# A change to a kernel

A Trainium2 kernel in raw Bass. Each change is traced through the code before it is run; then its result is given, and at the end why.

## The inputs

From the reference program:

~~~python
kernel_name = 'mk_decoder_preln_d1_seqx_r4_0f9587'
~~~

The reference program's inputs, by name, type and shape:

~~~text
x: float32 [4, 512, 512]
ctx_512: float32 [4, 512, 128]
L0_attn_wq_w: float32 [512, 512]
L0_attn_wq_b: float32 [512]
L0_attn_wk_w: float32 [512, 128]
L0_attn_wk_b: float32 [128]
L0_attn_wv_w: float32 [512, 128]
L0_attn_wv_b: float32 [128]
L0_attn_o_w: float32 [512, 512]
L0_attn_o_b: float32 [512]
L0_xattn_W: float32 [1, 256]
L0_xattn_b: float32 [1]
L0_ffn_gate_w: float32 [8, 512]
L0_ffn_w1: float32 [8, 512, 704]
L0_ffn_w2: float32 [8, 352, 512]
L0_ffn_sw1: float32 [352, 512]
L0_ffn_sw2: float32 [352, 512]
L0_ffn_sw3: float32 [512, 352]
~~~

## The kernel

This version passes the check below. Parts that the changes do not touch are left out, as marked.

~~~python
from contextlib import ExitStack
import concourse.bass as bass
from concourse import mybir
F32 = mybir.dt.float32
F16 = mybir.dt.float16
BF16 = mybir.dt.bfloat16
I32 = mybir.dt.int32
U32 = mybir.dt.uint32
ALU = mybir.AluOpType
ACT = mybir.ActivationFunctionType
AX = mybir.AxisListType
B, T, D = 4, 512, 512
P = 128
NT = T // P
KC = D // P
HEADS, KVH, DK = 16, 4, 32
REP = HEADS // KVH
CTX = 128
NE, FF = 8, 352
TOK = B * T
TT = TOK // P
RT = (2 * TOK + NE * (P - 1)) // P
ST = TT // 2
FCH = [(0, 128), (128, 128), (256, 96)]
W1N = KC * 2 * FF
W2N = len(FCH) * D
WN = 2 * (W1N + W2N)
WSCALE = 256.0
EPS = 1e-5
MAGIC = 0x5F3759DF
NEWTON = 13
N_LN = 2 + NEWTON
N_ROPE = 4 * 5
N_AFTER = 2 * N_LN + 2 + NT
SLAB = 3
ARENA = 9552
NPAR = 8
PAIRS = KVH * NT * 2
CHUNK = [4, 0, 1, 2, 3]
PROJ_BANK = [6, 7, 6, 7, 6]
V_BANK = [7, 6]
GROUP_BANK = [4, 6, 4, 6]
OUT_BANK = [5, 7, 5, 7]
ROW_BANK = [0, 2, 6]
XT_BANK = [6, 7, 0, 1]
NQKV = D + 2 * P
def wait_apart(eng, sem, value, carrier):
    eng.wait_ge(sem, value)
    if not isinstance(value, int):
        eng.sem_inc(carrier, 1)
class Chain:
    def __init__(self, eng, sem, base=0):
        self.eng, self.sem, self.base, self.n = eng, sem, base, 0
    def link(self, ins, carrier=None):
        self.n += 1
        ins.then_inc(self.sem, 1)
        if carrier is None:
            self.eng.wait_ge(self.sem, self.base + self.n)
        else:
            wait_apart(self.eng, self.sem, self.base + self.n, carrier)
def decoder_kernel(nc, x, ctx, wq, wk, wv, bqk, bv, wo, bo, wi, wj, b_x, gate, w1, w2, cosT, sinT,
# ... lines 62 to 65 left out
    SC = float(DK) ** -0.5
    with ExitStack() as stack:
        def sb(name, shape, dt):
            return stack.enter_context(nc.sbuf_tensor(name, shape, dt))
        def sem(name):
            return stack.enter_context(nc.semaphore(name))
        W = sb("W", [P, (NE + 1) * WN], F16)
        ident = sb("ident", [P, P], F32)
        stage = sb("stage", [P, W1N + W2N], F32)
# ... lines 75 to 77 left out
        def take(where, n):
            o = used[where]
            used[where] = o + n
            assert used[where] <= ((NE + 1) * WN // 2 if where == "w" else ARENA), (where, used)
            return (Wf if where == "w" else arena)[:, o:o + n]
        def take16(where, n):
            return take(where, n // 2).bitcast(F16)
# ... lines 85 to 95 left out
        cos_sb = take("w", T)
        sin_sb = take("w", T)
        th = take("w", NT * T).rearrange("p (t m) -> p t m", t=NT)
        wo_stage = th
        Qst = take16("w", HEADS * T).rearrange("p (h t) -> p h t", h=HEADS)
        qk_hi = take16("w", 5 * T).rearrange("p (c t) -> p c t", c=5)
        qk_lo = take16("w", 5 * T).rearrange("p (c t) -> p c t", c=5)
        ctx_sb = take("w", NT * CTX).rearrange("p (t d) -> p t d", t=NT)
        ctxT = take("w", T)
# ... lines 105 to 107 left out
        V = take("w", NT * P).rearrange("p (t d) -> p t d", t=NT)
        ones32 = take("w", DK)
        mk = take("w", P // 2).bitcast(BF16)
        identb = take("w", P // 2).bitcast(BF16)
# ... lines 112 to 115 left out
        stats = take("w", NT * 6).rearrange("p (t s) -> p t s", t=NT)
        mv = take("w", NT * 2).rearrange("p (t s) -> p t s", t=NT)
        stats2 = take("w", NT * 6).rearrange("p (t s) -> p t s", t=NT)
        mv2 = take("w", NT * 2).rearrange("p (t s) -> p t s", t=NT)
        nw = take("w", 16).rearrange("p (k t) -> p k t", k=4)
        nw2 = take("w", 16).rearrange("p (k t) -> p k t", k=4)
        sib = take("w", 4)
# ... lines 123 to 126 left out
        Kst = take16("a", KVH * T).rearrange("p (c t) -> p c t", c=KVH)
        qb = take("a", 2 * T).rearrange("p (s t) -> p s t", s=2)
        t1 = take("a", 2 * T).rearrange("p (s t) -> p s t", s=2)
        sh = take("a", T)
        rot = take("a", T)
        recip = rot
        Vn = sh.rearrange("p (t d) -> p t d", t=NT)
        zero = take("a", D)
        nm_hi = take16("a", T)
        nm_lo = take16("a", T)
        ps = stack.enter_context(nc.psum_tensor("ps", [P, 8, 512], F32))
# ... lines 138 to 146 left out
        stage_in = [sem("stage_in_w1"), sem("stage_in_w2")]
# ... lines 148 to 156 left out
        proj_ok = sem("proj_ok")
        qb_ok = sem("qb_ok")
        t1_ok = sem("t1_ok")
        rope_ok = sem("rope_ok")
        v_ok = sem("v_ok")
        ctxT_ps = sem("ctxT_ps")
# ... lines 163 to 185 left out
        whi_ok = sem("whi_ok")
        wlo_ok = sem("wlo_ok")
# ... lines 188 to 228 left out
        kones_ok = sem("kones_ok")
        v_waits = sem("v_waits")
        pool_waits = sem("pool_waits")
        mb_ok = sem("mb_ok")
        table_ok = sem("table_ok")
        ub = {"o": 0}
        def takeb(n):
            o = ub["o"]
            ub["o"] = o + n
            assert ub["o"] <= ARENA, ub["o"]
            return arena[:, o:o + n]
# ... lines 240 to 249 left out
        LG = lsr[:, 0:TT * NE].rearrange("p (t e) -> p t e", t=TT)
        sidx = lsr[:, TT * NE:2 * TT * NE].bitcast(U32).rearrange("p (t e) -> p t e", t=TT)
        R = lsr[:, 2 * TT * NE:].rearrange("p (t e) -> p t e", t=TT)
        cmt = lsr[:, 0:RT * NE].rearrange("p (i e) -> p i e", i=RT)
        srt = takeb(TT * 8).rearrange("p (t e) -> p t e", t=TT)
        EX = takeb(TT * NE).rearrange("p (t e) -> p t e", t=TT)
# ... lines 256 to 282 left out
        def static(v):
            return isinstance(v, int)
        def w_cols(off, o, n, rows_=P):
            return W[0:rows_, off + o:off + o + n] if static(off) else W[0:rows_, bass.ds(off + o, n)]
        def dram_rows(t_, base, n=P):
            return t_[base:base + n, :] if static(base) else t_[bass.ds(base, n), :]
        def pipeline(eng, base, n, step):
            loops = max(0, (n - 6) // 2) if n > ST else 0
            first = 4 if loops else 0
            for i in range(first):
                step(i, (i + base) % 2, i // 2)
            if loops:
                with eng.Fori(0, loops) as j:
                    step(j * 2 + 4, 0, j + 2)
                    step(j * 2 + 5, 1, j + 2)
            for i in range(first + 2 * loops, n + 2):
                step(i, (i + base) % 2, i // 2)
        def batches(eng, stage_fn):
            stage_fn(0)
            with eng.Fori(1, B - 2) as b:
                stage_fn(b)
            stage_fn(B - 2)
            stage_fn(B - 1)
        def has(b, ahead):
            return not static(b) or 0 <= b + ahead < B
        first_rows = -(-(WN // 2) // D)
# ... lines 309 to 312 left out
        def _(sp):
            def load_x(b):
                sp.wait_ge(xt_ok, b * NT)
                sp.dma_start(xb, dram_rows(x_rows, b * T, T).rearrange("(t p) d -> p t d", p=P)).then_inc(x_in, 16)
            def load_ctx(b):
                sp.wait_ge(ctxT_ps, b)
                sp.dma_start(ctx_sb, dram_rows(ctx_rows, b * T, T).rearrange("(t p) d -> p t d", p=P))\
                    .then_inc(ctx_ld, 16)
            def load_stacks(b):
                sp.wait_ge(pair_ok, 2 * PAIRS * b)
                sp.wait_ge(rope_ok, 5 * b + 1)
                for c in range(KVH):
                    k_hi, k_lo = qk_hi[32 * c:32 * c + 32, 4, :], qk_lo[32 * c:32 * c + 32, 4, :]
                    for at, src in ((0, k_hi), (32, k_hi), (64, k_lo)):
                        sp.dma_start(Kst[at:at + 32, c, :], src).then_inc(kst_in, 16)
                sp.wait_ge(rope_ok, 5 * b + 5)
                for r in range(REP):
                    q_hi, q_lo = qk_hi[32 * r:32 * r + 32, 0:4, :], qk_lo[32 * r:32 * r + 32, 0:4, :]
                    for at, src in ((0, q_hi), (32, q_lo), (64, q_hi)):
                        sp.dma_start(Qst[at:at + 32, r:HEADS:REP, :], src).then_inc(qst_in, 16)
            def load_negmax(b):
                sp.wait_ge(nmhi_ok, b + 1)
                sp.wait_ge(nmlo_ok, b + 1)
                sp.dma_start(Qst[96:97, :, :], nm_hi[0:HEADS, :]).then_inc(nm_in, 16)
                sp.dma_start(Qst[97:98, :, :], nm_lo[0:HEADS, :]).then_inc(nm_in, 16)
            def load_xr(b):
                sp.wait_ge(st_out, 16 * 2 * NT * b)
                sp.dma_start(xr, dram_rows(x_rows, b * T, T).rearrange("(t p) d -> p t d", p=P)).then_inc(xr_in, 16)
            def store_rows(b):
                for t in range(NT):
                    sp.wait_ge(x3_ok, NT * b + t + 1)
                    sp.dma_start(dram_rows(x3d, b * T + t * P), x2[:, t, :]).then_inc(st_out, 16)
                for t in range(NT):
                    sp.wait_ge(h3_ok, NT * b + t + 1)
                    sp.dma_start(dram_rows(h3d, b * T + t * P), xr[:, t, :]).then_inc(st_out, 16)
            load_x(0)
            for lo, n, src in ((0, D, wq), (D, P, wk), (D + P, P, wv)):
                sp.dma_start(wstage[:, :, lo:lo + n], src.rearrange("(k p) n -> p k n", p=P)).then_inc(wqkv_in, 16)
            for dst, src in ((bqk_sb[:, 0:5], bqk), (cos_sb, cosT), (sin_sb, sinT), (bv_sb, bv), (wj_sb, wj),
                             (wi_sb[:, 0:1], wi), (bx_sb[:, 0:1], b_x), (bo_sb, bo)):
                sp.dma_start(dst, src).then_inc(par_in, 16)
# ... lines 354 to 360 left out
            def batch(b):
                load_negmax(b)
                if has(b, 2):
                    load_x(b + 2)
                if has(b, -1):
                    store_rows(b - 1)
                load_xr(b)
                if has(b, 1):
                    load_stacks(b + 1)
                    load_ctx(b + 1)
# ... lines 371 to 383 left out
                def load(i, slot):
                    if not (static(i) and i + fb < 2):
                        sp.wait_ge(bt_ps, i + (base - 1))
                    sp.dma_start(bx[:, slot, :], dram_rows(src, i * P + src0)).then_inc(b_in[slot], 16)
# ... lines 388 to 405 left out
                def load_half(u):
                    if u < 2 * (NE + 1 - SLAB) - 2:
                        sp.wait_ge(wlo_ok, 2 * SLAB + u + 1)
                        s, half = SLAB + 1 + u // 2, u % 2
                        o, _, cols, r = halves[half]
                        sp.dma_start(stage[:, o:o + cols].rearrange("p (k n) -> p k n", n=r),
                                     (w1, w2)[half][s].rearrange("(k p) n -> p k n", p=P)).then_inc(stage_sp[half], 16)
# ... lines 413 to 429 left out
        def _(pool):
# ... lines 431 to 441 left out
            def rope_cos(b):
                for k in range(5):
                    pool.wait_ge(qb_ok, 5 * b + k + 1)
                    pool.wait_ge(rope_ok, 5 * b + max(0, k - 1))
                    pool.tensor_tensor(t1[:, k % 2, :], qb[:, k % 2, :], cos_sb, ALU.mult).then_inc(t1_ok, 1)
            def add_bias(b):
                pool.wait_ge(xr_in, 16 * b + 16)
                for t in range(NT):
                    pool.tensor_tensor(xr[:, t, :], xr[:, t, :], bo_sb, ALU.add).then_inc(xrb_ok, 1)
            def select(b):
                for u in range(PAIRS):
                    wait_apart(pool, p_ok, PAIRS * b + u + 1, pool_waits)
                    blk = pT[:, u % 4, :, 0:P]
                    pool.affine_select(out=blk, in_=blk, compare_op=ALU.is_ge, fill=0.0, base=0,
                                       pattern=[[0, 2], [1, P]], channel_multiplier=-1).then_inc(mask_ok, 1)
            def load_expert(s):
                for h in range(2):
                    if not (static(s) and s == 0):
                        pool.wait_ge(wlo_ok, s * 2 + (h - 1))
                    src = (w1, w2)[h]
                    src = src[s:s + 1] if static(s) else src[bass.ds(s, 1)]
                    o, _, n, r = halves[h]
                    pool.dma_start(stage[:, o:o + n].rearrange("p (k n) -> p k n", n=r),
                                   src.rearrange("o (k p) n -> p (o k) n", p=P)).then_inc(stage_in[h], 16)
# ... lines 466 to 470 left out
            def batch(b):
                if has(b, 1):
                    rope_cos(b + 1)
                select(b)
                add_bias(b)
                if has(b, 1):
                    load_expert(b + 1)
            batches(pool, batch)
# ... lines 479 to 509 left out
        def _(a):
            def project(b):
                a.wait_ge(proj_ok, 7 * b)
                for t in range(NT):
                    a.wait_ge(xt_ok, NT * b + t + 1)
                    a.activation(xhi[:, :, t * P:(t + 1) * P],
                                 ps[:, XT_BANK[t], :].rearrange("p (k t) -> p k t", k=KC), ACT.Copy).then_inc(xhi_ok, 1)
                if static(b) and b == 0:
                    a.wait_ge(par_in, 16 * NPAR)
                for k in range(5):
                    a.wait_ge(proj_ok, 7 * b + k + 1)
                    a.wait_ge(rope_ok, 5 * b + max(0, k - 1))
                    a.activation(qb[:, k % 2, :], ps[:, PROJ_BANK[k], :], ACT.Identity,
                                 bias=bqk_sb[:, CHUNK[k]:CHUNK[k] + 1], scale=1.0 / WSCALE).then_inc(qb_ok, 1)
            def context(b):
                a.wait_ge(ctxT_ps, b + 1)
                a.activation(ctxT, ps[:, 4, :], ACT.Copy).then_inc(ctxT_ok, 1)
                a.wait_ge(sj_ps, b + 1)
                a.wait_ge(sib_ok, b + 1)
                a.wait_ge(x3_ok, NT * b)
                if static(b) and b == 0:
                    a.wait_ge(wo_ok, 1)
                for t in range(NT):
                    a.activation(th[:, t, :], ps[:, 4, :], ACT.Tanh, bias=sib[:, t:t + 1], scale=0.5).then_inc(th_ok, 1)
            def negmax(b):
                a.wait_ge(mt_ps, b + 1)
                a.wait_ge(nm_in, 32 * b)
                a.activation(nm_hi[0:HEADS, :], ps[0:HEADS, 5, :], ACT.Copy, scale=-1.0).then_inc(nmhi_ok, 1)
            def exps(b):
                for u in range(PAIRS):
                    n = T - P * (u // 2 % NT)
                    a.wait_ge(pair_ok, PAIRS * (2 * b + 1) + u + 1) if static(b) else \
                        a.wait_ge(pair_ok, b * (2 * PAIRS) + (PAIRS + u + 1))
                    if not static(b) or PAIRS * b + u >= 4:
                        if static(b) or u >= 4:
                            a.wait_ge(pv_ok, PAIRS * b + (u - 3))
                        else:
                            a.wait_ge(pv_ok, PAIRS * b)
                    a.activation(pT[:, u % 4, :, 0:n], ps[:, 2 * (u % 2):2 * (u % 2) + 2, 0:n], ACT.Exp, scale=SC)\
                        .then_inc(p_ok, 1)
            def high_part(s, half):
                o, dst, n, _ = halves[half]
                if static(s) and s > SLAB:
                    a.wait_ge(stage_sp[half], (s - SLAB) * 16)
                    if s >= NE - 1:
                        a.wait_ge(sc_out[0], 32 * first_rows)
                    if s == NE:
                        a.wait_ge(sc_out[1], 32 * (TT - first_rows))
                else:
                    a.wait_ge(stage_in[half], s * 16 + 16)
                a.activation(w_cols(s * WN, dst, n), stage[:, o:o + n], ACT.Copy, scale=WSCALE).then_inc(whi_ok, 1)
            a.wait_ge(wqkv_in, 48)
            a.activation(wqkv_hi[:, :, 0:D], wstage[:, :, 0:D], ACT.Copy, scale=WSCALE)
            a.activation(wqkv_hi[:, :, D:NQKV], wstage[:, :, D:NQKV], ACT.Copy, scale=WSCALE).then_inc(wqkv_hi_ok, 1)
            project(0)
            def copy_values(b):
                a.wait_ge(v_ok, 2 * b + 2)
                a.wait_ge(pv_ok, PAIRS * b)
                a.activation(V, Vn, ACT.Copy).then_inc(vc_ok, 1)
            copy_values(0)
            a.wait_ge(wo_in, 16)
            a.activation(wo_hi, wo_stage, ACT.Copy, scale=WSCALE).then_inc(wo_hi_ok, 1)
            def batch(b):
                negmax(b)
                if has(b, 1):
                    project(b + 1)
                exps(b)
                context(b)
                if has(b, 1):
                    copy_values(b + 1)
                    for half in range(2):
                        high_part(b, half)
            batches(a, batch)
            def router():
                def step(i, k):
                    a.wait_ge(bt_ps, i + 1)
                    if not static(i) or i >= 2:
                        a.wait_ge(lg_ps, i - 1)
                    a.activation(bhi[:, k, :, :], ps[:, 6 * k, :].rearrange("p (k t) -> p k t", k=KC), ACT.Copy)\
                        .then_inc(bhi_ok, 1)
                step(0, 0)
                step(1, 1)
                for half in range(2):
                    high_part(SLAB, half)
                with a.Fori(1, TT // 2) as j:
                    step(j * 2, 0)
                    step(j * 2 + 1, 1)
            def tiles(base, n, mode):
                fb = base - TT
                def hi_part(i, k):
                    a.wait_ge(bt_ps, i + (base + 1))
                    if static(i) and i + fb < 2:
                        a.wait_ge(lg_ps, TT)
                    else:
                        a.wait_ge(up_ps, i + (fb - 1))
                    a.activation(bhi[:, k, :, :], ps[:, 0, :].rearrange("p (k t) -> p k t", k=KC), ACT.Copy)\
                        .then_inc(bhi_ok, 1)
                def step(i, k, h):
                    if not static(i) or i < n:
                        a.wait_ge(up_ps, i + (fb + 1))
                        if not static(i) or i + fb >= 2:
                            a.wait_ge(act_ok, i + (fb - 1))
                        a.activation(sil[:, k, :], ps[:, 1 + 2 * k, 0:FF], ACT.Silu, scale=1.0 / WSCALE)\
                            .then_inc(silu_ok, 1)
                    if not static(i) or i + 1 < n:
                        hi_part(i + 1, 1 - k)
                    if not static(i) or 1 <= i <= n:
                        a.wait_ge(at_ps, i + fb)
                        if not static(i) or i + fb >= 3:
                            a.wait_ge(dn_ps, i + (fb - 2))
                        a.activation(ahi[:, 1 - k, :, :], ps[:, 5, 0:3 * P].rearrange("p (k t) -> p k t", k=3), ACT.Copy)\
                            .then_inc(ahi_ok, 1)
                    if mode == "routed" and (not static(i) or i >= 2):
                        a.wait_ge(dn_ps, i + (fb - 1))
                        a.wait_ge(y_out[k], h * 16 + (fb // 2 - 1) * 16)
                        a.activation(yb[:, k, :], ps[:, 6, :], ACT.Copy, scale=1.0 / WSCALE).then_inc(y_ok, 1)
                    if mode == "shared":
                        for u in units_at[i]:
                            high_part(SLAB + 1 + u // 2, u % 2)
                        if i == 2:
                            a.wait_ge(diff_ok, 1)
                            a.activation(EX, EX, ACT.Exp).then_inc(e_ok, 1)
                hi_part(0, base % 2)
                pipeline(a, base, n, step)
            a.wait_ge(h3_ok, NT * B)
            a.wait_ge(st_out, 16 * 2 * NT * B)
            router()
            tiles(TT, ST, "shared")
            tiles(TT + ST, RT, "routed")
            tiles(TT + ST + RT, ST, "final")
        @block.vector
        def _(v):
            def newton(ch, mv_, nw_):
                var, half, tmp, y = (nw_[:, i, :] for i in range(4))
                ch.link(v.tensor_scalar(var, mv_[:, :, 1], EPS, None, ALU.add))
                ch.link(v.tensor_scalar(tmp.bitcast(I32), var.bitcast(I32), 1, None, ALU.arith_shift_right))
                ch.link(v.tensor_scalar(half, var, -0.5, None, ALU.mult))
                ch.link(v.tensor_scalar(y.bitcast(I32), tmp.bitcast(I32), -1, MAGIC, ALU.mult, ALU.add))
                for _ in range(3):
                    ch.link(v.tensor_tensor(tmp, y, y, ALU.mult))
                    ch.link(v.tensor_tensor(tmp, tmp, half, ALU.mult))
                    ch.link(v.scalar_tensor_tensor(out=y, in0=tmp, scalar=1.5, in1=y, op0=ALU.add, op1=ALU.mult))
            def norm_stats(ch, src, st, mv_):
                for t in range(NT):
                    ins = v.bn_stats(st[:, t, :], src[:, t, :])
                ch.link(ins, v_waits)
                for t in range(NT):
                    ins = v.bn_aggr(mv_[:, t, :], st[:, t, :])
                ch.link(ins)
            def x_chain(b):
                return Chain(v, ch_ln, b * N_LN)
            def x_stats(b, ch):
                v.wait_ge(x_in, 16 * b + 16)
                norm_stats(ch, xb, stats, mv)
            def x_divide():
                for t in range(NT):
                    v.tensor_scalar(xb[:, t, :], xb[:, t, :], mv[:, t, 0:1], nw[:, 3, t:t + 1], ALU.subtract,
                                    ALU.mult).then_inc(xn_ok, 1)
            def norm_x(b):
                ch = x_chain(b)
                x_stats(b, ch)
                newton(ch, mv, nw)
                x_divide()
            def low_parts_of_rows(b):
                for t in range(NT):
                    v.wait_ge(xhi_ok, NT * b + t + 1)
                    v.tensor_tensor(xlo[:, :, t * P:(t + 1) * P],
                                    ps[:, XT_BANK[t], :].rearrange("p (k t) -> p k t", k=KC),
                                    xhi[:, :, t * P:(t + 1) * P], ALU.subtract).then_inc(xlo_ok, 1)
            def project(b):
                ch = Chain(v, ch_rope, b * N_ROPE)
                wait_apart(v, vc_ok, b, v_waits)
                v.wait_ge(kst_in, 16 * 3 * KVH * b)
                v.wait_ge(qst_in, 16 * 3 * REP * b)
                for k, c in enumerate(CHUNK):
                    wait_apart(v, qb_ok, 5 * b + k + 1, v_waits)
                    ch.link(v.stream_shuffle(sh, qb[:, k % 2, :], [(i + DK // 2) % DK for i in range(DK)]))
                    ch.link(v.tensor_tensor(sh, sh, sin_sb, ALU.mult))
                    v.wait_ge(t1_ok, 5 * b + k + 1)
                    ch.link(v.tensor_tensor(rot, t1[:, k % 2, :], sh, ALU.add))
                    ch.link(v.tensor_copy(qk_hi[:, c, :], rot))
                    v.tensor_tensor(qk_lo[:, c, :], rot, qk_hi[:, c, :], ALU.subtract).then_inc(rope_ok, 1)
                    v.wait_ge(rope_ok, 5 * b + k + 1)
                assert ch.n == N_ROPE, ch.n
            def values(b):
                for half in range(2):
                    v.wait_ge(proj_ok, 7 * b + 6 + half)
                    for i in range(2):
                        ins = v.scalar_tensor_tensor(out=Vn[:, 2 * half + i, :],
                                                     in0=ps[:, V_BANK[half], i * P:(i + 1) * P], scalar=1.0 / WSCALE,
                                                     in1=bv_sb, op0=ALU.mult, op1=ALU.add)
                    ins.then_inc(v_ok, 1)
            def maxima(b):
                for u in range(PAIRS):
                    t, hp = u // (HEADS // 2), u % (HEADS // 2)
                    v.wait_ge(pair_ok, b * (2 * PAIRS) + (u + 1))
                    if u == 0:
                        v.wait_ge(mt_ps, b)
                    bank = ROW_BANK[u % 3]
                    v.tensor_reduce(m[:, t, 2 * hp:2 * hp + 2], ps[:, bank:bank + 2, 0:P * (t + 1)],
                                    AX.X, ALU.max).then_inc(m_ok, 1)
                v.wait_ge(nmhi_ok, b + 1)
                v.scalar_tensor_tensor(out=nm_lo[0:HEADS, :], in0=ps[0:HEADS, 5, :], scalar=-1.0,
                                       in1=nm_hi[0:HEADS, :], op0=ALU.mult, op1=ALU.subtract).then_inc(nmlo_ok, 1)
            def normalise(b, c):
                v.wait_ge(pv_ok, PAIRS * b + (8 * c + 8))
                v.wait_ge(oTp_ok, KVH * b + c)
                rc0 = 2 * c + 1
                v.reciprocal(recip, ps[:, GROUP_BANK[c] + 1, :]).then_inc(rc_ok, 1)
                v.wait_ge(rc_ok, b * (2 * KVH) + rc0)
                v.tensor_tensor(recip, ps[:, GROUP_BANK[c], :], recip, ALU.mult).then_inc(oT_ok, 1)
                v.wait_ge(oT_ok, KVH * b + (c + 1))
                v.tensor_copy(oT_hi[:, c, :], recip).then_inc(rc_ok, 1)
                v.wait_ge(rc_ok, b * (2 * KVH) + (rc0 + 1))
                v.tensor_tensor(oT_lo[:, c, :], recip, oT_hi[:, c, :], ALU.subtract).then_inc(oTp_ok, 1)
            def context(b):
                v.wait_ge(si_ps, b + 1)
                v.wait_ge(th_ok, NT * b)
                v.tensor_scalar(sib, ps[:, 5, 0:NT], bx_sb[:, 0:1], 0.5, ALU.add, ALU.mult).then_inc(sib_ok, 1)
            def add_output(b, t):
                if t == 0:
                    v.wait_ge(st_out, 16 * 2 * NT * b)
                v.wait_ge(op_ps, NT * b + (t + 1))
                v.wait_ge(xrb_ok, NT * b + (t + 1))
                v.scalar_tensor_tensor(out=x2[:, t, :], in0=ps[:, OUT_BANK[t], :], scalar=1.0 / WSCALE,
                                       in1=xr[:, t, :], op0=ALU.mult, op1=ALU.add).then_inc(x2_ok, 1)
            def after_chain(b):
                return Chain(v, ch_op, b * N_AFTER)
            def x2_stats(b, ch):
                v.wait_ge(x2_ok, NT * b + NT)
                norm_stats(ch, x2, stats2, mv2)
                newton(ch, mv2, nw2)
                ch.link(v.tensor_tensor(lnB, mv2[:, :, 0], nw2[:, 3, :], ALU.mult))
                v.tensor_scalar(lnA, nw2[:, 3, :], 0.4, 1.0, ALU.mult, ALU.add)
                ch.link(v.tensor_scalar(lnB, lnB, -0.4, 0.3, ALU.mult, ALU.add))
            def form_x3(b, ch):
                v.wait_ge(th_ok, NT * b + NT)
                for t in range(NT):
                    ch.link(v.tensor_scalar(x2[:, t, :], x2[:, t, :], lnA[:, t:t + 1], lnB[:, t:t + 1], ALU.mult,
                                            ALU.add))
                    v.scalar_tensor_tensor(out=x2[:, t, :], in0=th[:, t, :], scalar=0.3, in1=x2[:, t, :],
                                           op0=ALU.mult, op1=ALU.add).then_inc(x3_ok, 1)
            def x3_stats(b, ch):
                v.wait_ge(x3_ok, NT * b + NT)
                norm_stats(ch, x2, stats2, mv2)
                newton(ch, mv2, nw2)
            def form_h3(b, ch):
                for t in range(NT):
                    v.tensor_scalar(xr[:, t, :], x2[:, t, :], mv2[:, t, 0:1], nw2[:, 3, t:t + 1], ALU.subtract,
                                    ALU.mult).then_inc(h3_ok, 1)
                assert ch.n == N_AFTER, ch.n
            def low_part(s, half):
                o, dst, n, _ = halves[half]
                v.wait_ge(whi_ok, s * 2 + (half + 1))
                v.scalar_tensor_tensor(out=w_cols(s * WN, dst + n, n), in0=stage[:, o:o + n], scalar=WSCALE,
                                       in1=w_cols(s * WN, dst, n), op0=ALU.mult, op1=ALU.subtract).then_inc(wlo_ok, 1)
            v.memset(Kst[96:98, :, :], 1.0).then_inc(kones_ok, 1)
            norm_x(0)
            low_parts_of_rows(0)
            v.wait_ge(wqkv_hi_ok, 1)
            v.scalar_tensor_tensor(out=wqkv_lo.rearrange("p k n -> p (k n)"), in0=stage[:, 0:KC * NQKV], scalar=WSCALE,
                                   in1=wqkv_hi.rearrange("p k n -> p (k n)"), op0=ALU.mult,
                                   op1=ALU.subtract).then_inc(wqkv_ok, 1)
            v.wait_ge(par_in, 16 * NPAR)
            project(0)
            values(0)
            norm_x(1)
            v.wait_ge(wo_hi_ok, 1)
            v.scalar_tensor_tensor(out=wo_lo, in0=wo_stage, scalar=WSCALE, in1=wo_hi, op0=ALU.mult,
                                   op1=ALU.subtract).then_inc(wo_ok, 1)
            def batch(b):
                maxima(b)
                if has(b, 1):
                    low_parts_of_rows(b + 1)
                    project(b + 1)
                    values(b + 1)
                ch = after_chain(b - 1) if has(b, -1) else None
                normalise(b, 0)
                if ch:
                    x2_stats(b - 1, ch)
                    form_x3(b - 1, ch)
                normalise(b, 1)
                if ch:
                    x3_stats(b - 1, ch)
                    form_h3(b - 1, ch)
                normalise(b, 2)
                normalise(b, 3)
                context(b)
                add_output(b, 0)
                if has(b, 2):
                    xch = x_chain(b + 2)
                    x_stats(b + 2, xch)
                if has(b, 1):
                    low_part(b, 0)
                add_output(b, 1)
                if has(b, 2):
                    newton(xch, mv, nw)
                if has(b, 1):
                    low_part(b, 1)
                add_output(b, 2)
                if has(b, 2):
                    x_divide()
                add_output(b, 3)
            batches(v, batch)
            ch = after_chain(B - 1)
            x2_stats(B - 1, ch)
            form_x3(B - 1, ch)
            x3_stats(B - 1, ch)
            form_h3(B - 1, ch)
            v.wait_ge(st_out, 16 * 2 * NT * B)
            rch = Chain(v, r_dve)
            v.wait_ge(g_in, 16)
            rch.link(v.tensor_scalar(g_f, g_f, WSCALE, None, ALU.mult))
            v.memset(ps[96:P, 5, 2 * P:3 * P], 0.0).then_inc(g_ok, 1)
            rch.link(v.tensor_copy(g_hi, g_f))
            v.tensor_tensor(g_lo, g_f, g_hi, ALU.subtract).then_inc(g_ok, 1)
            def router():
                def lo_part(i, k):
                    v.wait_ge(bhi_ok, i + 1)
                    v.tensor_tensor(blo[:, k, :, :], ps[:, 6 * k, :].rearrange("p (k t) -> p k t", k=KC), bhi[:, k, :, :],
                                    ALU.subtract).then_inc(blo_ok, 1)
                def take_logits(i, k):
                    v.wait_ge(lg_ps, i + 1)
                    row = LG[:, i, :] if static(i) else LG[:, bass.ds(i, 1), :].rearrange("p o e -> p (o e)")
                    v.tensor_scalar(row, ps[:, 7 - 2 * k, 0:NE], 1.0 / WSCALE, None, ALU.mult).then_inc(lg_ok, 1)
                lo_part(0, 0)
                lo_part(1, 1)
                take_logits(0, 0)
                for half in range(2):
                    low_part(SLAB, half)
                with v.Fori(1, TT // 2) as j:
                    lo_part(j * 2, 0)
                    take_logits(j * 2 - 1, 1)
                    lo_part(j * 2 + 1, 1)
                    take_logits(j * 2, 0)
                take_logits(TT - 1, 1)
            def best_two():
                v.wait_ge(bconst, 5)
                v.wait_ge(lg_ok, TT)
                for t in range(TT):
                    ins = v.max(srt[:, t, :], LG[:, t, :])
                rch.link(ins)
                for t in range(TT):
                    ins = v.max_index(sidx[:, t, :], srt[:, t, :], LG[:, t, :])
                rch.link(ins)
                v.tensor_tensor(EX, srt, srt[:, :, 0:1].to_broadcast([P, TT, NE]), ALU.subtract).then_inc(diff_ok, 1)
                for c in range(2):
                    rch.link(v.tensor_copy(idx_f[:, c, :], sidx[:, :, c]))
                for c, one_hot in ((0, M1), (1, M2)):
                    rch.link(v.tensor_tensor(one_hot, iota8, idx_f[:, c, :].unsqueeze(2).to_broadcast([P, TT, NE]),
                                             ALU.is_equal))
                v.tensor_tensor(Mb, M1.rearrange("p t e -> p (t e)"), M2.rearrange("p t e -> p (t e)"), ALU.add)\
                    .then_inc(mb_ok, 1)
            def count_pairs():
                v.wait_ge(cnt_ps, 1)
                tot = ps[:, 7, TT * NE:2 * TT * NE].rearrange("p (t e) -> p t e", t=TT)
                rch.link(v.memset(pre[:, 0, :], 0.0))
                for t in range(1, TT):
                    rch.link(v.tensor_tensor(pre[:, t, :], tot[:, t - 1, :], pre[:, t - 1, :], ALU.add))
                rch.link(v.tensor_tensor(nte[:, 0, :], tot[:, TT - 1, :], pre[:, TT - 1, :], ALU.add))
                rch.link(v.tensor_tensor(cmp, it128, nte[:, 0, :].unsqueeze(2).to_broadcast([P, NE, 16]), ALU.is_lt))
                rch.link(v.tensor_reduce(nte[:, 1, :], cmp, AX.X, ALU.add))
                rch.link(v.tensor_copy(nte[:, 2, 0:1], nte[:, 1, 0:1]))
                for e in range(1, NE):
                    rch.link(v.tensor_tensor(nte[:, 2, e:e + 1], nte[:, 2, e - 1:e], nte[:, 1, e:e + 1], ALU.add))
            def place_pairs():
                rch.link(v.tensor_tensor(cmt, itile, nte[:, 2:3, :].to_broadcast([P, RT, NE]), ALU.is_ge))
                rch.link(v.tensor_reduce(toff_f[:, 0:RT], cmt, AX.X, ALU.add))
                rch.link(v.tensor_scalar(toff_f[:, 0:RT], toff_f[:, 0:RT], float(NE - 1), float(WN), ALU.min, ALU.mult))
                v.tensor_scalar(toff[:, 0:RT], toff_f[:, 0:RT], float(WN), None, ALU.add).then_inc(table_ok, 1)
                rch.link(v.tensor_tensor(nte[:, 3, :], nte[:, 2, :], nte[:, 1, :], ALU.subtract))
                rch.link(v.tensor_scalar(nte[:, 3, :], nte[:, 3, :], float(P), None, ALU.mult))
                rch.link(v.tensor_tensor(R, ps[:, 7, 0:TT * NE].rearrange("p (t e) -> p t e", t=TT), pre, ALU.add))
                rch.link(v.tensor_tensor(R, R, nte[:, 3:4, :].to_broadcast([P, TT, NE]), ALU.add))
                for c, one_hot in ((0, M1), (1, M2)):
                    rch.link(v.tensor_tensor(one_hot, one_hot, R, ALU.mult))
                    rch.link(v.tensor_reduce(slot_f[:, c, :], one_hot, AX.X, ALU.add))
                v.tensor_copy(slot_i, slot_f).then_inc(route_ok, 1)
            def weigh_pairs():
                v.wait_ge(e_ok, 1)
                rch.link(v.tensor_reduce(zs[:, 0, :], EX, AX.X, ALU.add))
                rch.link(v.reciprocal(zs[:, 1, :], zs[:, 0, :]))
                for c in range(2):
                    rch.link(v.tensor_tensor(zs[:, 2 + c, :], EX[:, :, c], zs[:, 1, :], ALU.mult))
                rch.link(v.scalar_tensor_tensor(out=zs[:, 0, :], in0=zs[:, 2, :], scalar=1e-20, in1=zs[:, 3, :],
                                                op0=ALU.add, op1=ALU.add))
                rch.link(v.reciprocal(zs[:, 1, :], zs[:, 0, :]))
                for c in range(2):
                    rch.link(v.tensor_tensor(w12[:, c, :], zs[:, 2 + c, :], zs[:, 1, :], ALU.mult))
            def tiles(base, n, mode):
                fb = base - TT
                def lo_part(i, k):
                    v.wait_ge(bhi_ok, i + (base + 1))
                    v.tensor_tensor(blo[:, k, :, :], ps[:, 0, :].rearrange("p (k t) -> p k t", k=KC), bhi[:, k, :, :],
                                    ALU.subtract).then_inc(blo_ok, 1)
                def add_rows(acc, rows, t, k):
                    nonlocal added
                    for c in range(2):
                        ins = v.scalar_tensor_tensor(out=acc, in0=rows[:, k, c, :], scalar=w12[:, c, t:t + 1], in1=acc,
                                                     op0=ALU.mult, op1=ALU.add)
                        if c == 0:
                            added += 1
                            ins.then_inc(fch, 1)
                            v.wait_ge(fch, added)
                    return ins
                added = 0
                def step(i, k, h):
                    if not static(i) or i < n:
                        v.wait_ge(silu_ok, i + (fb + 1))
                        if not static(i) or i + fb >= 2:
                            v.wait_ge(at_ps, i + (fb - 1))
                        v.scalar_tensor_tensor(out=act[:, k, :], in0=ps[:, 2 + 2 * k, 0:FF], scalar=1.0 / WSCALE,
                                               in1=sil[:, k, :], op0=ALU.mult, op1=ALU.mult).then_inc(act_ok, 1)
                    if not static(i) or i + 1 < n:
                        lo_part(i + 1, 1 - k)
                    if not static(i) or 1 <= i <= n:
                        v.wait_ge(ahi_ok, i + fb)
                        v.tensor_tensor(alo[:, 1 - k, :, :], ps[:, 5, 0:3 * P].rearrange("p (k t) -> p k t", k=3),
                                        ahi[:, 1 - k, :, :], ALU.subtract).then_inc(alo_ok, 1)
                    if mode == "final" and i >= 2:
                        s, seen = i % 2, i // 2
                        v.wait_ge(xs_in[s], 16 * seen)
                        v.wait_ge(ge_in[s], 32 * seen)
                        add_rows(xs[:, s, :], ge, i - 2, s).then_inc(fx_ok, 1)
                        v.wait_ge(fx_ok, i - 1)
                        if i >= 4:
                            v.wait_ge(fin_out[s], 16 * (seen - 1))
                        v.tensor_copy(fin[:, s, :], xs[:, s, :]).then_inc(fin_ok, 1)
                        v.wait_ge(x3_in[s], 16 * (ST // 2 + seen))
                        v.wait_ge(gd_in[s], 32 * seen)
                        add_rows(x3b[:, s, :], gd, ST + i - 2, s).then_inc(x3g_ok, 1)
                        v.wait_ge(x3g_ok, i - 1)
                    if mode != "routed" and i >= 2:
                        s, seen = i % 2, i // 2
                        v.wait_ge(dn_ps, i + (fb - 1))
                        v.wait_ge(x3_in[s], 16 * seen + (16 * (ST // 2) if mode == "final" else 0))
                        if i + fb >= 4:
                            v.wait_ge(y_out[k], 16 * ((i - 2 + fb) // 2))
                        v.scalar_tensor_tensor(out=yb[:, k, :], in0=ps[:, 6, :], scalar=1.0 / WSCALE, in1=x3b[:, s, :],
                                               op0=ALU.mult, op1=ALU.add).then_inc(y_ok, 1)
                    if mode == "shared":
                        if i == 0:
                            place_pairs()
                        if i == 2:
                            weigh_pairs()
                        for u in units_at[i]:
                            low_part(SLAB + 1 + u // 2, u % 2)
                lo_part(0, base % 2)
                if mode == "shared":
                    best_two()
                    count_pairs()
                pipeline(v, base, n, step)
            router()
            tiles(TT, ST, "shared")
            tiles(TT + ST, RT, "routed")
            tiles(TT + ST + RT, ST, "final")
        @block.tensor
        def _(pe):
            def project(b):
                for t in range(NT):
                    pe.wait_ge(xn_ok, NT * b + (t + 1))
                    if t < 2:
                        pe.wait_ge(v_ok, 2 * b)
                    for k in range(KC):
                        ins = pe.transpose(ps[:, XT_BANK[t], k * P:(k + 1) * P], xb[:, t, k * P:(k + 1) * P], ident[:, :])
                    ins.then_inc(xt_ok, 1)
                pe.wait_ge(xlo_ok, NT * b + 1)
                pe.wait_ge(xhi_ok, NT * b + NT)
                if static(b) and b == 0:
                    pe.wait_ge(wqkv_hi_ok, 1)
                terms = ((wqkv_hi, xhi), (wqkv_hi, xlo), (wqkv_lo, xhi))
                for k, c in enumerate(CHUNK):
                    if k >= 2:
                        pe.wait_ge(qb_ok, 5 * b + (k - 1))
                    n = 0
                    for wpart, xpart in terms:
                        if k == 0 and xpart is xlo:
                            pe.wait_ge(xlo_ok, NT * b + NT)
                        if static(b) and b == 0 and k == 0 and wpart is wqkv_lo:
                            pe.wait_ge(wqkv_ok, 1)
                        for kc in range(KC):
                            ins = pe.matmul(ps[:, PROJ_BANK[k], :], wpart[:, kc, c * P:(c + 1) * P], xpart[:, kc, :],
                                            start=(n == 0), stop=(n == 3 * KC - 1))
                            n += 1
                    ins.then_inc(proj_ok, 1)
                for half in range(2):
                    pe.wait_ge(qb_ok, 5 * b + (4 + half))
                    for i in range(2):
                        t, n = 2 * half + i, 0
                        for wpart, xpart in terms:
                            for kc in range(KC):
                                ins = pe.matmul(ps[:, V_BANK[half], i * P:(i + 1) * P], xpart[:, kc, t * P:(t + 1) * P],
                                                wpart[:, kc, D + P:NQKV], start=(n == 0), stop=(n == 3 * KC - 1))
                                n += 1
                    ins.then_inc(proj_ok, 1)
            def context(b):
                pe.wait_ge(ctx_ld, 16 * b + 16)
                pe.wait_ge(oT_ok, KVH * b + 3)
                for t in range(NT):
                    ins = pe.transpose(ps[:, 4, t * P:(t + 1) * P], ctx_sb[:, t, :], ident[:, :])
                ins.then_inc(ctxT_ps, 1)
                pe.wait_ge(ctxT_ok, b + 1)
                for t in range(NT):
                    ins = pe.matmul(ps[:, 5, t:t + 1], ctxT[:, t * P:(t + 1) * P], wi_sb[:, 0:1], start=True, stop=True)
                ins.then_inc(si_ps, 1)
                pe.matmul(ps[:, 4, :], wj_sb, ctxT, start=True, stop=True).then_inc(sj_ps, 1)
# ... lines 1016 to 1040 left out
            def attend(b):
                LAG = 2
                def products(u):
# ... lines 1044 to 1046 left out
                    if u % 8 == 0:
# ... lines 1048 to 1051 left out
                        elif c == 1:
                            if has(b, 1):
                                pe.wait_ge(v_ok, 2 * b + 4)
                        else:
                            pe.wait_ge(oT_ok, KVH * b + (c - 1))
                    for bank, left in ((GROUP_BANK[c], V[:, j, c * DK:(c + 1) * DK]), (GROUP_BANK[c] + 1, ones32)):
                        for i in range(2):
                            r = 2 * r2 + i
                            ins = pe.matmul(ps[r * DK:(r + 1) * DK, bank, P * j:T], left, pT[:, u % 4, i, 0:n],
                                            start=(j == 0), stop=(j == NT - 1), tile_position=(0, r * DK))
                    ins.then_inc(pv_ok, 1)
                pe.wait_ge(nm_in, 32 * b + 32)
# ... lines 1064 to 1092 left out
            pe.wait_ge(kones_ok, 1)
            project(0)
            pe.wait_ge(par_in, 16 * NPAR)
            def batch(b):
                row_scores(b)
                if has(b, 1):
                    project(b + 1)
                attend(b)
                context(b)
                output(b)
            batches(pe, batch)
            def router():
                def transpose_rows(i, k):
                    pe.wait_ge(row_in[i // NT], 16)
                    if i >= 2:
                        pe.wait_ge(blo_ok, i - 1)
                    for c in range(KC):
                        ins = pe.transpose(ps[:, 6 * k, c * P:(c + 1) * P], rows16[:, i, c * P:(c + 1) * P], ident[:, :])
                    ins.then_inc(bt_ps, 1)
                def logits(i, k):
                    pe.wait_ge(blo_ok, i + 1)
                    if i >= 2:
                        pe.wait_ge(lg_ok, i - 1)
                    n = 0
                    for left, g in ((bhi, g_hi), (bhi, g_lo), (blo, g_hi)):
                        for c in range(KC):
                            ins = pe.matmul(ps[:, 7 - 2 * k, 0:NE], left[:, k, c, :], g[:, c, :], start=(n == 0),
                                            stop=(n == 3 * KC - 1))
                            n += 1
                    ins.then_inc(lg_ps, 1)
# ... lines 1123 to 1127 left out
            def tiles(base, n, mode):
                fb = base - TT
                def transpose_rows(i, k, h):
                    pe.wait_ge(b_in[k], 16 * ((i + fb) // 2 + 1) if static(i) else h * 16 + (fb // 2 + 1) * 16)
                    pe.wait_ge(blo_ok, i + base)
                    for c in range(KC):
                        ins = pe.transpose(ps[:, 0, c * P:(c + 1) * P], bx[:, k, c * P:(c + 1) * P], ident[:, :])
                    ins.then_inc(bt_ps, 1)
                def expert_of(i):
                    if mode != "routed":
                        return 0
                    at = toff[0:1, i:i + 1] if static(i) else toff[0:1, bass.ds(i, 1)]
                    return pe.value_load(at, min_val=WN, max_val=NE * WN)
# ... lines 1141 to 1154 left out
                def down(i, k):
                    off = expert_of(i)
                    pe.wait_ge(alo_ok, i + (fb + 1))
                    pe.wait_ge(y_ok, i + fb) if not static(i) or i + fb >= 1 else None
                    n = 0
                    for left, part in ((ahi, 0), (ahi, 1), (alo, 0)):
                        for c, (_, r) in enumerate(FCH):
                            ins = pe.matmul(ps[:, 6, :], left[0:r, k, c, :],
                                            w_cols(off, 2 * W1N + part * W2N + c * D, D, r), start=(n == 0), stop=(n == 8))
                            n += 1
                    ins.then_inc(dn_ps, 1)
                def step(i, k, h):
# ... lines 1167 to 1170 left out
                    if not static(i) or 1 <= i <= n:
                        pe.wait_ge(act_ok, i + fb)
                        if not static(i) or i + fb >= 2:
                            pe.wait_ge(alo_ok, i + (fb - 1))
                        for c, (o, r) in enumerate(FCH):
                            ins = pe.transpose(ps[0:r, 5, c * P:(c + 1) * P], act[:, 1 - k, o:o + r], ident[:, :])
                        ins.then_inc(at_ps, 1)
# ... lines 1178 to 1195 left out
def rope_tables():
    import numpy as np
    half = DK // 2
    inv = (1.0 / 10000.0 ** (np.arange(half, dtype=np.float32) / np.float32(half))).astype(np.float32)
    ang = np.arange(T, dtype=np.float32)[None, :] * inv[:, None]
    cos, sin = np.cos(ang).astype(np.float32), np.sin(ang).astype(np.float32)
    return (np.ascontiguousarray(np.tile(np.concatenate([cos, cos]), (P // DK, 1))),
            np.ascontiguousarray(np.tile(np.concatenate([-sin, sin]), (P // DK, 1))))
def kernel(**inputs):
# ... lines 1205 to 1225 left out
    for name, a in ins.items():
        a = np.ascontiguousarray(a)
        arrays["in_" + name] = a
        aps[name] = nc.dram_tensor("in_" + name, a.shape, mb.dt.float32, kind="ExternalInput").ap()
    aps["out"] = nc.dram_tensor("out_0", (B, T, D), mb.dt.float32, kind="ExternalOutput").ap()
    for name, n in (("h3d", TOK), ("xsd", TOK), ("x3d", TOK), ("disp", RT * P), ("yd", RT * P)):
        aps[name] = nc.dram_tensor(name, (n, D), mb.dt.float32).ap()
# ... lines 1233 to 1236 left out
~~~

## The check

Each version is built for the chip and then run in the instruction-level simulator with its race detector on. The run must end, and the outputs must be finite and agree with the reference within bounds. A version can fail by a data race, a semaphore race, a deadlock, NaN or inf, wrong values, a read of memory that it has not written, or a refusal by the build. The simulator fills memory that was never written with NaN and refuses most reads of bytes that still belong to an earlier tile. The race detector takes semaphore waits and drains, with what follows from them, as order. Queue order serves between TensorE's matmuls and transposes, except in the row-tile case below; on another engine it does not order a compute instruction's write after an earlier compute instruction's read, whatever the distance. It also counts as data races, when nothing orders them, two engines on one PSUM bank and 32-partition quadrant, reads included; two matmuls from different row tiles of one tiling mode into one bank and quadrant; and two Pool instructions in which different Q7 cores both read or both write the same 16 partitions, the cores being counted from each operand's start partition. A wait on an engine's compute instruction covers its earlier compute instructions. Most reads of SBUF or PSUM bytes last written under another tensor's name are refused, padding included.

## Change 1, to the kernel above

~~~diff
--- before.py
+++ after.py
@@ -676,20 +676,26 @@
                     v.tensor_tensor(xlo[:, :, t * P:(t + 1) * P],
                                     ps[:, XT_BANK[t], :].rearrange("p (k t) -> p k t", k=KC),
                                     xhi[:, :, t * P:(t + 1) * P], ALU.subtract).then_inc(xlo_ok, 1)
-            def project(b):
+            def rotate(b):
                 ch = Chain(v, ch_rope, b * N_ROPE)
                 wait_apart(v, vc_ok, b, v_waits)
                 v.wait_ge(kst_in, 16 * 3 * KVH * b)
                 v.wait_ge(qst_in, 16 * 3 * REP * b)
-                for k, c in enumerate(CHUNK):
-                    wait_apart(v, qb_ok, 5 * b + k + 1, v_waits)
-                    ch.link(v.stream_shuffle(sh, qb[:, k % 2, :], [(i + DK // 2) % DK for i in range(DK)]))
-                    ch.link(v.tensor_tensor(sh, sh, sin_sb, ALU.mult))
-                    v.wait_ge(t1_ok, 5 * b + k + 1)
-                    ch.link(v.tensor_tensor(rot, t1[:, k % 2, :], sh, ALU.add))
-                    ch.link(v.tensor_copy(qk_hi[:, c, :], rot))
-                    v.tensor_tensor(qk_lo[:, c, :], rot, qk_hi[:, c, :], ALU.subtract).then_inc(rope_ok, 1)
-                    v.wait_ge(rope_ok, 5 * b + k + 1)
+                for k in range(6):
+                    if k < 5:
+                        wait_apart(v, qb_ok, 5 * b + k + 1, v_waits)
+                        exchange = v.stream_shuffle(sh, qb[:, k % 2, :], [(i + DK // 2) % DK for i in range(DK)])
+                    if k >= 1:
+                        c = CHUNK[k - 1]
+                        v.tensor_tensor(qk_lo[:, c, :], rot, qk_hi[:, c, :], ALU.subtract).then_inc(rope_ok, 1)
+                    if k < 5:
+                        ch.link(exchange)
+                        ch.link(v.tensor_tensor(sh, sh, sin_sb, ALU.mult))
+                        v.wait_ge(t1_ok, 5 * b + k + 1)
+                        v.wait_ge(rope_ok, 5 * b + k)
+                        ch.link(v.tensor_tensor(rot, t1[:, k % 2, :], sh, ALU.add))
+                        ch.link(v.tensor_copy(qk_hi[:, CHUNK[k], :], rot))
+                v.wait_ge(rope_ok, 5 * b + 5)
                 assert ch.n == N_ROPE, ch.n
             def values(b):
                 for half in range(2):
@@ -771,7 +777,7 @@
                                    in1=wqkv_hi.rearrange("p k n -> p (k n)"), op0=ALU.mult,
                                    op1=ALU.subtract).then_inc(wqkv_ok, 1)
             v.wait_ge(par_in, 16 * NPAR)
-            project(0)
+            rotate(0)
             values(0)
             norm_x(1)
             v.wait_ge(wo_hi_ok, 1)
@@ -781,7 +787,7 @@
                 maxima(b)
                 if has(b, 1):
                     low_parts_of_rows(b + 1)
-                    project(b + 1)
+                    rotate(b + 1)
                     values(b + 1)
                 ch = after_chain(b - 1) if has(b, -1) else None
                 normalise(b, 0)
@@ -799,8 +805,6 @@
                 if has(b, 2):
                     xch = x_chain(b + 2)
                     x_stats(b + 2, xch)
-                if has(b, 1):
-                    low_part(b, 0)
                 add_output(b, 1)
                 if has(b, 2):
                     newton(xch, mv, nw)
@@ -810,6 +814,8 @@
                 if has(b, 2):
                     x_divide()
                 add_output(b, 3)
+                if has(b, 1):
+                    low_part(b, 0)
             batches(v, batch)
             ch = after_chain(B - 1)
             x2_stats(B - 1, ch)
~~~

### Trace

1. The diff, in order.
 - Hunk 1: `project` becomes `rotate` on VectorE, with six trips. The `qk_lo` subtract of chunk k-1 is now issued after the shuffle of chunk k. It touches `sh`, `rot`, `qb`, `t1`, `qk_hi`, `qk_lo` and semaphores `ch_rope`, `rope_ok`, `qb_ok`, `t1_ok`.
 - Hunks 2 and 3: the two calls are renamed.
 - Hunk 4: `low_part(b, 0)` is removed from between `x_stats(b + 2, xch)` and `add_output(b, 1)`.
 - Hunk 5: `low_part(b, 0)` is placed after `add_output(b, 3)`, therefore after `low_part(b, 1)`. It touches `stage`, `W`, `whi_ok` and `wlo_ok`.

2. Chain count in `rotate`. Trips k = 0..4 link the shuffle, the multiply by `sin_sb`, the add and the copy: 4 × 5 = 20 = `N_ROPE = 4 * 5`. Trip 5 links nothing. The assert holds.

3. Is the late link of `exchange` a fault? The shuffle is created first, the subtract next, and then `ch.link(exchange)` attaches `then_inc` to the shuffle and emits the wait. `norm_stats` and `values` attach increments to a held instruction too. The wait on `ch_rope` stands before the in-place multiply on `sh`, so the multiply sees the finished shuffle.

4. Hazards inside `rotate`.
 - `sh`: the shuffle of trip k overwrites what the add of trip k-1 read. That add was linked, so its wait has passed.
 - `rot`: the add of trip k overwrites what the subtract of chunk k-1 reads. Before it stands `v.wait_ge(rope_ok, 5 * b + k)`. With b = 0: trip 0 waits for 0; trip 1 for 1, posted by the subtract of chunk 0; trip 4 for 4. The Trainium skill's VectorE page warns that the per-op DRAIN alone does not make a same-engine read-after-write safe; this pair is a write-after-read, and here a semaphore orders it.
 - `qk_hi[:, c, :]`: the copy of chunk k-1 is linked before the subtract that reads it.
 - After the loop, `v.wait_ge(rope_ok, 5 * b + 5)` covers chunk 4 before `values` writes `Vn`, which is `sh`. It also covers `recip`, which is `rot`.

5. Can the delayed `rope_ok` cause a cycle? ScalarE waits `rope_ok >= 5b + max(0, k-1)` before writing `qb[:, k % 2, :]`. VectorE waits `qb_ok >= 5b+k+1` at the top of trip k.
 - k = 2: ScalarE needs `rope_ok` 1, the subtract of chunk 0, issued in trip 1 before VectorE's wait for `qb_ok` 3.
 - k = 4: ScalarE needs 3, the subtract of chunk 2, issued in trip 3.
 - Pool's `t1` product uses the same thresholds. For k = 4 it needs 3, already issued, and VectorE's wait for `t1_ok` comes in trip 4.
 No cycle arises.

6. Buffer reuse by other engines. `qb[:, 0, :]` is rewritten for k = 2 once `rope_ok` reaches 1. That subtract was issued after the shuffle of chunk 0 and after the `t1_ok` wait for chunk 0, which covers Pool's read of `qb`. `t1[:, 0, :]` is rewritten for k = 2 on the same value; its reader, the add of chunk 0, was linked earlier. SP's `load_stacks` waits `rope_ok >= 5b+1`, posted after chunk 4's pair (CHUNK[0] = 4) is complete, and 5b+5 for all. These hold.

7. The moved `low_part`. Its body is:
 `v.wait_ge(whi_ok, s * 2 + (half + 1))`
 then `in0=stage[:, o:o + n]`, then `.then_inc(wlo_ok, 1)`.
 In the old order for b = 0, the half 0 read raised `wlo_ok` to 1 and the half 1 read raised it to 2. In the new order for b = 0, `low_part(0, 1)` waits `whi_ok >= 2` and raises `wlo_ok` to 1; then come `add_output(0, 2)`, `x_divide`, `add_output(0, 3)`, and `low_part(0, 0)` raises it to 2. ScalarE raises `whi_ok` to 2 without needing either low part, so no wait is starved here.

8. Who counts on the meaning of `wlo_ok`? Pool's `load_expert(s)`:
 `pool.wait_ge(wlo_ok, s * 2 + (h - 1))`
 followed by `pool.dma_start(stage[:, o:o + n]...`.
 Pool's batch 0 calls `load_expert(1)`:
 - h = 0: wait `wlo_ok >= 1`, then the DMA of w1[1] overwrites half 0 of `stage`.
 - h = 1: wait `wlo_ok >= 2`, then w2[1] overwrites half 1.
 The value 1 used to say that half 0 had been read. It now says that half 1 has been read.

9. Does anything else order the half 0 DMA after `low_part(0, 0)`? Before it, Pool's batch 0 runs `rope_cos(1)`, `select(0)` and `add_bias(0)`, whose waits are `qb_ok`, `rope_ok`, `p_ok` and `xr_in`. None is raised by an instruction that follows `low_part(0, 0)`. A wait on `low_part(0, 1)` covers earlier VectorE instructions, and `low_part(0, 0)` is later. In the other direction, `low_part(0, 0)` waits only for `whi_ok >= 1`, which belongs to expert 0's cast and does not await the new DMA. The DMA's write of `stage` half 0 and VectorE's read of it are therefore unordered.

10. Middle trips: b = 1 has `load_expert(2)` with h = 0 waiting for 3, while VectorE posts 3 from `low_part(1, 1)` and 4 from `low_part(1, 0)`. The last such trip, b = 2, has threshold 5 and the same inversion. The old value 3 or 5 again names the wrong half.

11. Consequence in data. If the DMA lands first, `low_part(0, 0)` computes 256 × w1[1] minus the high part of w1[0], a wrong residual. Between the two VectorE instructions lie two `add_output` calls and a divide pass, so there is time for it. The half 1 DMA is sound: value 2 comes after both reads.

12. Can this hang? Pool's h = 1 wait for 2 is met by `low_part(0, 0)`, which needs only `whi_ok`. `add_output(0, 3)` ahead of it waits on `op_ps` and `xrb_ok`; Pool issues `add_bias` before `load_expert`. `output` is left out, but nothing printed makes it depend on `wlo_ok`. SP's later thresholds start at `2 * SLAB + u + 1` = 7, after all six batch low parts. No hang follows from the printed lines.

13. Weighing. The rotation rewrite holds, with `rot` closed by `wait_ge(rope_ok, 5 * b + k)`. The reordered low parts leave the Pool DMA into `stage` half 0 unordered with VectorE's read, from batch 0 on every schedule. Wrong values are a possible later effect, but the race is met first. The forecast is a data race on `stage`.

Verdict before the run: it fails with a data race (chance of passing: 3 in 100).

### Result

The version failed with a data race.

~~~text
RaceCondition: Single-core race (core 0)
WRITE(stage) without proper synchronization with prior op READ(stage) which is DVE instruction #200, but this WRITE is only synchronized with DVE instructions through #193. The current op is SDMA packets on SWDGE queue 0 (qPoolDynamic) engines 0,1,2,3,4,5,6,7,8,9,10,11,12,13,14,15 (#2 on engine 0).
Prior Instruction I-2425 : DVE TensorScalarPtr wait:S[whi_ok]>=1 out=[dt.float16@W_set+2816:[[78336, 128], [1, 2816]]] in=[dt.float32@stage_set:[[4352, 128], [1, 2816]], 256, dt.float16@W_set:[[78336, 128], [1, 2816]]] op0=AluOpType.mult reverse0=False op1=AluOpType.subtract reverse1=False apply_transpose=False is_tensor_scalar_addr=False is_scalar_tensor_tensor=True is_tensor_tensor_scan=False negate_second_output=False  update:S[wlo_ok]++1
Current Instruction I-644 :  PL DMACopy wait:S[wlo_ok]>=1 out=[dt.float32@stage_set:[[4352, 128], [704, 4], [1, 704]]] in=[dt.float32@in_w1_set+360448:[[704, 128], [90112, 4], [1, 704]]] queue=qPoolDynamic mode=Copy oob_is_err=True cce_op=AluOpType.bypass single_packet=False ant_dge_precooked=False  update:S[stage_in_w1]+=16
~~~

## Trying a fix

Steps 8 and 9 found it: current I-644 is Pool's w1 load, `wait:S[wlo_ok]>=1`, covered only through DVE #193; prior I-2425, DVE #200, is `low_part(0, 0)`, still reading `stage`. Both halves' loads must wait for `s * 2`, which keeps the moved call; step 10's thresholds are mended likewise.

~~~diff
--- before.py
+++ after.py
@@ -458,5 +458,5 @@
                 for h in range(2):
                     if not (static(s) and s == 0):
-                        pool.wait_ge(wlo_ok, s * 2 + (h - 1))
+                        pool.wait_ge(wlo_ok, s * 2)
                     src = (w1, w2)[h]
                     src = src[s:s + 1] if static(s) else src[bass.ds(s, 1)]
~~~

Count `2 * s` comes only after both low parts of expert s-1, so both DMAs follow every read of `stage`. The next increments of `wlo_ok` need these DMAs and then ScalarE's casts, so the semaphore stays ordered. Pool already waited for this count before half 1, and the low parts of expert s-1 that raise it do not need the half 0 DMA of expert s, which leaves no new cycle. SP's thresholds start at 7, where half 0 is again first. A fault in `rotate` that the race hid is the main remaining risk, and a small one. Chance of passing: 93 in 100.

The patched version passed the check.

The run confirms that the race on `stage` is gone and that nothing else fails in the simulator; the patched version was not run on a chip. It cures the fault and keeps the change whole. The cause's "must wait" is too strong: putting `low_part(b, 1)` after the moved call would also restore the count's meaning. Given up is the overlap of one half's load with the other half's low part.

## Why change 1 failed

The rule comes from the code: `wlo_ok` is one count that both halves raise, so a count names the reads before it only in the order in which VectorE makes them. The kernel before the change was protected by `low_part(b, 0)` standing ahead of `low_part(b, 1)`.

A chip is exposed too: the Trainium skill's DMA page says waits happen on the issuing sequencer, and this wait passes early. A DMA landing first would give a wrong low part (not run).

The trace in hindsight. The forecast before the change's run was right, and steps 8 and 9 decided it.

Recounted: the chain total 4 × 5 = 20, the old Pool thresholds 1, 3 and 5 for b = 0, 1, 2, and SP's first threshold 2 × 3 + 0 + 1 = 7 all stand. With the repair the half 0 thresholds are 2, 4 and 6.

Step 12 partly rested on the left-out `output`, and said so. The patched version still has the `rotate` rewrite, which settles in the simulator the doubts closed in steps 2 to 6. The wrong values of step 11 were not run.

To carry over. When calls that raise one shared counter are reordered, check each waiter that takes a particular count to mean a particular call, here Pool's reload of one half of `stage`.
